# A change to a kernel

A Trainium2 kernel in raw Bass. Each change is traced through the code before it is run; then its result is given, and at the end why.

## The inputs

From the reference program:

~~~python
kernel_name = 'mk_seq_postln_d4_jaxref_r8_6eb67b'
~~~

The reference program's inputs, by name, type and shape:

~~~text
L0_attn_x: float32 [16, 256, 128]
L0_attn_Wq: float32 [128, 128]
L0_attn_bq: float32 [128]
L0_attn_Wk: float32 [128, 128]
L0_attn_bk: float32 [128]
L0_attn_Wv: float32 [128, 128]
L0_attn_bv: float32 [128]
L0_attn_Wo: float32 [128, 128]
L0_attn_bo: float32 [128]
L0_ffn_router_w: float32 [128, 8]
L0_ffn_w1: float32 [8, 128, 512]
L0_ffn_b1: float32 [8, 512]
L0_ffn_w2: float32 [8, 512, 128]
L0_ffn_b2: float32 [8, 128]
L1_attn_W: float32 [384, 128]
L1_attn_b: float32 [384]
L1_ffn_W_r: float32 [128, 128]
L1_ffn_W_k: float32 [128, 128]
L1_ffn_W_v: float32 [128, 128]
L1_ffn_mu_r: float32 [128]
L1_ffn_mu_k: float32 [128]
L2_attn_Wq: float32 [128, 128]
L2_attn_Wk: float32 [128, 128]
L2_attn_Wv: float32 [128, 128]
L2_attn_Wo: float32 [128, 128]
L2_ffn_W_r: float32 [128, 128]
L2_ffn_W_k: float32 [128, 128]
L2_ffn_W_v: float32 [128, 128]
L2_ffn_mu_r: float32 [128]
L2_ffn_mu_k: float32 [128]
L3_attn_W_q: float32 [128, 64]
L3_attn_W_k: float32 [128, 64]
L3_attn_W_v: float32 [128, 64]
L3_attn_W_o: float32 [64, 128]
L3_ffn_gate_w: float32 [16, 128]
L3_ffn_w1: float32 [16, 128, 512]
L3_ffn_w2: float32 [16, 512, 128]
~~~

## The kernel

This version passes the check below. Parts that the changes do not touch are left out, as marked.

~~~python
from contextlib import ExitStack
import numpy as np
import concourse.bass as bass
from concourse import mybir
P = 128
D = 128
SEQS = 16
S = 256
TILES = SEQS * S // P
HEADS = 16
DH = D // HEADS
SLOTS = 4
EPS = 1e-5
E0 = 8
F = 512
FC = F // P
CAP0 = SEQS * S
ROOM0 = CAP0 + S
GROUPS0 = 2 * SEQS + E0 - 1
E3 = 16
CAP3 = 320
# ... lines 22 to 33 left out
class Seq:
    def __init__(self, n, slot, least, turn):
        self.n, self.slot, self.least, self.turn = n, slot, least, turn
    def back(self, k):
        return self.n - (k if isinstance(self.n, int) else min(k, self.least))
def sweep(eng, lags, step, n=SEQS, lead=0):
    def peeled(s):
        step(lambda k: Seq(s - k, (s - k) % SLOTS, s - k, (s - k) // SLOTS) if 0 <= s - k < n else None)
    first = lags - 1 + lead
    full = n - first
    for s in range(first):
        peeled(s)
    with eng.Fori(0, full // SLOTS) as i:
        for c in range(SLOTS):
            s0 = first + c
            step(lambda k: Seq(SLOTS * i + (s0 - k), (s0 - k) % SLOTS, s0 - k,
                               i + (s0 - k) // SLOTS))
    for s in range(first + full // SLOTS * SLOTS, n + lags - 1):
        peeled(s)
def wait(eng, sem, n):
    if isinstance(n, int) and n <= 0:
        return
    eng.wait_ge(sem, n)
# ... lines 57 to 64 stand in the diff
        def sem(name):
            return ctx.enter_context(nc.semaphore(name))
        xg = sb("xg", [P, TILES, D])
        wm = sb("wm", [P, len(MATS), D])
        cv = sb("cv", [P, len(COLS)])
        row1 = sb("row1", [1, len(ROWS) * D])
        rowb = sb("rowb", [P, len(ROWS), D])
        ident = sb("ident", [P, P])
# ... lines 73 to 86 left out
        zero_col = sb("zero_col", [P, 1])
        EM = max(E0, E3)
        NG = GROUPS0 + 1
        LD = 64
        rw0 = sb("rw0", [P, E0])
        rw3 = sb("rw3", [P, E3])
# ... lines 93 to 95 left out
        iota_g = sb("iota_g", [P, NG])
        base0 = sb("base0", [P, 2, E0])
        base3 = sb("base3", [P, 2, E3])
# ... lines 99 to 101 left out
        zt = sb("zt", [P, CAP3])
# ... lines 103 to 119 left out
        scr = nc.dram_tensor("scr", (SLOTS, 2, 3, P, S), BF16).ap()
        def psum(name, shape, dt=F32):
            return ctx.enter_context(nc.psum_tensor(name, shape, dt))
        p0 = psum("p0", [P, 512])
# ... lines 124 to 127 left out
        passed = sem("passed")
# ... lines 129 to 182 left out
        def load_x(sp, q, done, normed):
            sp.wait_ge(ln_x, 2 * normed) if normed else sp.wait_ge(x_in, 16)
            wait_apart(sp, xt_ps, done + q.back(3), passed)
            sp.dma_start(xs[q.slot][:, :, :], xg[:, bass.ds(2 * q.n, 2), :]).then_inc(x_loaded[q.slot], 16)
        def transpose_x(pe, q, done):
            pe.wait_ge(x_loaded[q.slot], 16 * (done // SLOTS + q.turn + 1))
            pe.transpose(p0[:, 0:P], xs[q.slot][:, 0, :], ident[:, :])
            pe.transpose(p0[:, P:S], xs[q.slot][:, 1, :], ident[:, :]).then_inc(xt_ps, 1)
        def copy_xt(act, q, done):
            act.wait_ge(xt_ps, done + q.n + 1)
            nc.scalar.copy(xt[q.slot][:, 1:1 + S], p0[:, 0:S]).then_inc(xt_sb, 1)
        def norm_stats(dve, q, done):
# ... lines 195 to 197 left out
            for t in range(2):
                wait_apart(dve, ln_st, 2 * (done + q.n) + 1 + t, passed)
                nc.vector.bn_aggr(mv[q.slot][:, t, :], st[q.slot][:, t, :]).then_inc(ln_mv, 1)
        def norm_rstd(pool, q, done):
            wait_apart(pool, ln_mv, 2 * (done + q.n + 1), passed)
# ... lines 203 to 213 left out
        def heads_sync(sp, a, g, n):
            def step(at):
                if (q := at(0)):
                    load_x(sp, q, g, n)
                if (q := at(2)):
                    sp.wait_ge(mt_sb, a + q.n + 1)
                    for t in range(2):
                        sp.dma_start(qs[q.slot][48:51, :, t * P:t * P + P],
                                     mt[q.slot % 2][48 * t:48 * t + 48, :]).then_inc(mrows[q.slot], 16)
                if (q := at(0)):
                    sp.wait_ge(part3, a + q.n + 1)
                    for i in range(2):
                        sp.dma_start(scr[q.slot, i].rearrange("t p k -> p t k"),
                                     parts[q.slot % 2][:, :, i, :]).then_inc(to_scr, 16)
                    wait_apart(sp, to_scr, 32 * (a + q.n + 1), passed)
                    wait_apart(sp, ts_ps, 8 * (a + q.back(3)), passed)
                    for i, stack, lists in ((0, qs, ((0, 3), (0, 2), (0, 1))),
                                            (1, ks, ((0, 1), (0, 1), (0, 1), (1, 2), (1, 2), (2, 3)))):
                        at_row = 0
                        for lo, hi in lists:
                            src = scr[q.slot, i, lo:hi].rearrange("t (d h) k -> (t d) h k", h=HEADS)
                            sp.dma_start(stack[q.slot][at_row:at_row + 8 * (hi - lo), :, :],
                                         src).then_inc(stacked[q.slot], 16)
                            at_row += 8 * (hi - lo)
            sweep(sp, 5, step)
        def heads_tensor(pe, a, g, causal, layer):
            def scores_t(q, j):
                b, kt = j // 2, j % 2
                pe.wait_ge(stacked[q.slot], SPLITS * (a // SLOTS + q.turn + 1))
                pe.wait_ge(mrows[q.slot], 32 * (a // SLOTS + q.turn + 1))
                wait(pe, e_sb, 8 * (a + q.n) + j)
                for i in range(4):
                    h = 4 * b + i
                    dst = pt[:, i // 2, (i % 2) * S:(i % 2) * S + S]
# ... lines 248 to 258 left out
            def scores_m(q, j):
                b, qt = j // 2, j % 2
                if j == 0:
                    pe.wait_ge(stacked[q.slot], SPLITS * (a // SLOTS + q.turn + 1))
                wait(pe, ms_max, 8 * (a + q.n) + j)
                for i in range(4):
                    h = 4 * b + i
                    dst = pm[:, i // 2, (i % 2) * S:(i % 2) * S + S]
# ... lines 267 to 290 left out
            def step(at):
                for j in range(8):
# ... lines 293 to 298 left out
                    if j == 0:
                        if (q := at(0)):
                            wait(pe, v_sb, 2 * (a + q.n))
                            wait(pe, ont_sb, a + q.back(3))
                            transpose_x(pe, q, g)
                        if (q := at(2)):
                            wait(pe, res_sb, n_of(layer) + q.back(1))
                            if at(1):
                                pe.wait_ge(qk_sb, 2 * (a + at(1).n + 1))
                            wait_apart(pe, m_parts, 4 * (a + q.n + 1), passed)
# ... lines 309 to 311 left out
                    if j == 1 and (q := at(0)):
# ... lines 313 to 318 left out
                        wait(pe, res_sb, n_of(layer) + q.back(3))
# ... lines 320 to 353 left out
        def heads_scalar(act, a, g, causal):
# ... lines 355 to 361 left out
            def step(at):
                for j in range(8):
# ... lines 364 to 372 left out
                    if j == 0 and (q := at(2)):
                        act.wait_ge(mt_ps, a + q.n + 1)
                        wait(act, ts_ps, 8 * (a + q.back(1)))
                        nc.scalar.copy(mt[q.slot % 2][:, :], p1[0:96, :].bitcast(BF16)[:, 0:P]).then_inc(mt_sb, 1)
                    if j == 2 and (q := at(0)):
                        act.wait_ge(qk_sb, 2 * (a + q.n + 1))
                        wait(act, to_scr, 32 * (a + q.back(1)))
# ... lines 380 to 383 left out
                    if j == 6 and (q := at(3)):
                        act.wait_ge(ont_ps, a + q.n + 1)
                        wait(act, y_ps, a + q.back(1))
                        nc.scalar.copy(ont[q.slot % 2][:, :], p0[:, 0:S]).then_inc(ont_sb, 1)
            sweep(act, 5, step)
        def heads_vector(dve, a, n, causal, layer):
            def row_max(q, j):
                b, qt = j // 2, j % 2
                dve.wait_ge(ms_ps, 8 * (a + q.n) + j + 1)
                if j == 0:
                    wait(dve, m_parts, 4 * (a + q.back(1)))
# ... lines 395 to 398 left out
            def step(at):
                for j in range(8):
                    if (q := at(1)):
                        row_max(q, j)
                    if j == 0 and (q := at(4)):
                        dve.wait_ge(y_ps, a + q.n + 1)
                        wait(dve, ln_x, 2 * (n + q.back(3)))
# ... lines 406 to 410 left out
                        else:
                            nc.vector.tensor_tensor(res[q.slot][:, :, :], y,
                                                    xg[:, bass.ds(2 * q.n, 2), :], ALU.add).then_inc(res_sb, 1)
                        norm_stats(dve, q, n)
                    if j == 1 and (q := at(0)):
                        dve.wait_ge(qk_ps, a + q.n + 1)
                        wait(dve, part3, a + q.back(1))
# ... lines 418 to 428 left out
                        for t in range(2):
                            v = p0[:, t * P:t * P + P].rearrange("p (h d) -> p h d", h=HEADS)
                            dst = va[q.slot][:, t, :, 0:DH]
# ... lines 432 to 434 left out
                            else:
                                nc.vector.tensor_copy(dst, v).then_inc(v_sb, 1)
# ... lines 437 to 457 left out
                if (q := at(1)):
# ... lines 459 to 461 left out
                    wait(dve, mt_ps, a + q.back(1))
# ... lines 463 to 473 left out
        def heads_pool(pool, a, n, layer):
            def step(at):
                if (q := at(4)):
                    norm_rstd(pool, q, n)
                if (q := at(0)):
                    s = q.slot % 2
                    pool.wait_ge(part1, a + q.n + 1)
                    nc.gpsimd.tensor_tensor(rem[s][:, :, :], qk[s][:, :, :], parts[s][:, 0, :, :],
                                            ALU.subtract).then_inc(rest1, 1)
                    pool.wait_ge(part2, a + q.n + 1)
                    nc.gpsimd.tensor_tensor(parts[s][:, 2, :, :], rem[s][:, :, :], parts[s][:, 1, :, :],
                                            ALU.subtract).then_inc(part3, 1)
                if layer == 0 and (q := at(3)):
                    pool.wait_ge(x_in, 16)
                    pool.wait_ge(rows_sb, len(ROWS))
                    wait(pool, res_sb, q.back(3))
                    for t in range(2):
                        ins = nc.gpsimd.tensor_tensor(xb[q.slot][:, t:t + 1, :], xg[:, bass.ds(2 * q.n + t, 1), :],
                                                      row("bo0").unsqueeze(1), ALU.add)
                    ins.then_inc(xb_sb, 1)
            sweep(pool, 5, step)
        pt0, pt1, pm0, pm1, po0, po1 = (b[:, i, :] for b in (pt, pm, po) for i in range(2))
# ... lines 496 to 541 left out
        def single_scalar(act, g):
            def step(at):
                if (q := at(0)):
                    copy_xt(act, q, g)
                if (q := at(1)):
                    s = q.slot % 2
                    act.wait_ge(s1_nb, q.n + 1)
                    wait(act, y1_ps, q.back(1))
                    for t in range(2):
                        nc.scalar.activation(e1[s][:, t, :], pt1[:, t * S:t * S + S], ACT.Exp,
                                             bias=nb1[s][:, t:t + 1], scale=1.0 / D,
                                             accum_out=sum1[s][:, t:t + 1]).then_inc(e1_sb, 1)
            sweep(act, 4, step)
        def single_vector(dve, n):
            def step(at):
# ... lines 557 to 566 left out
                if (q := at(0)):
# ... lines 568 to 572 left out
                    wait(dve, vn_sb, 2 * (q.back(1)))
# ... lines 574 to 589 left out
        def add_x(dve, q, bank):
            nc.vector.tensor_tensor(res[q.slot][:, :, :], bank[:, 0:S].rearrange("p (t d) -> p t d", t=2),
                                    xg[:, bass.ds(2 * q.n, 2), :], ALU.add).then_inc(res_sb, 1)
# ... lines 593 to 602 left out
            def step(at):
                if (q := at(1)):
                    s = q.slot % 2
                    pe.wait_ge(mix_sb, 2 * (a + q.n + 1))
                    wait(pe, r_sb, a + q.n)
                    for t in range(2):
                        last = pe.matmul(p1[:, t * P:t * P + P], mix[s][:, 0, t * P:t * P + P], mat(f"r{layer}"),
                                         start=True, stop=True)
                    last.then_inc(r_ps, 1)
                    wait(pe, kr_sb, a + q.n)
                    pe.matmul(pt0[:, 0:S], mat(f"m{layer}"), mix[s][:, 1, :], start=True, stop=True).then_inc(k_ps, 1)
                if (q := at(0)):
                    wait(pe, xt_sb, g + q.n)
                    transpose_x(pe, q, g)
                if (q := at(2)):
                    pe.wait_ge(ka_sb, a + q.n + 1)
                    wait(pe, gv_sb, a + q.n)
                    for t in range(2):
                        last = pe.matmul(pt1[:, t * P:t * P + P], ka[q.slot % 2][:, t * P:t * P + P],
                                         mat(f"w{layer}"), start=True, stop=True)
                    last.then_inc(vf_ps, 1)
            sweep(pe, 4, step)
        def mixing_scalar(act, a, g):
            def step(at):
                if (q := at(0)):
                    copy_xt(act, q, g)
                if (q := at(1)):
                    act.wait_ge(r_ps, a + q.n + 1)
                    nc.scalar.activation(rs[q.slot][:, :, :], p1[:, 0:S].rearrange("p (t d) -> p t d", t=2),
                                         ACT.Sigmoid).then_inc(r_sb, 1)
                    act.wait_ge(k_ps, a + q.n + 1)
                    wait(act, ka_sb, a + q.back(1))
                    nc.scalar.activation(kr[q.slot % 2][:, :], pt0[:, 0:S], ACT.Relu).then_inc(kr_sb, 1)
            sweep(act, 4, step)
        def mixing_vector(dve, a, g, n, layer):
            def step(at):
                if (q := at(3)):
                    norm_apply(dve, q, n)
                if (q := at(0)):
                    s = q.slot % 2
                    dve.wait_ge(xt_sb, g + q.n + 1)
                    wait(dve, k_ps, a + q.back(1))
# ... lines 645 to 663 left out
        def mixing_pool(pool, a, n):
            def step(at):
                if (q := at(1)):
                    s = q.slot % 2
                    pool.wait_ge(kr_sb, a + q.n + 1)
                    wait(pool, vf_ps, a + q.back(1))
                    nc.gpsimd.tensor_tensor(ka[s][:, :], kr[s][:, :], kr[s][:, :], ALU.mult).then_inc(ka_sb, 1)
                if (q := at(2)):
                    norm_rstd(pool, q, n)
            sweep(pool, 4, step)
        def norm_pool(pool, n, lags, lag):
            def step(at):
                if (q := at(lag)):
                    norm_rstd(pool, q, n)
# ... lines 678 to 698 left out
        def linear_tensor(pe, g, n):
            def step(at):
                if (q := at(2)):
# ... lines 702 to 707 left out
                    pe.matmul(po0[:, LD:2 * LD], am[s][:, 2, :], k1, start=False, stop=True).then_inc(o3_ps, 1)
# ... lines 709 to 725 left out
                if (q := at(2)):
# ... lines 727 to 729 left out
                    pe.transpose(po1[:, 0:P], o3[q.slot % 2][:, :, :].rearrange("p t d -> p (t d)"),
                                 ident[:, :]).then_inc(ot3_ps, 1)
                if (q := at(0)):
# ... lines 733 to 736 left out
                    pe.matmul(p0[0:LD, S:2 * S], wl[:, 2, :], xq, start=True, stop=True).then_inc(t3_ps, 1)
# ... lines 738 to 751 left out
        def linear_scalar(act, g):
            def step(at):
                if (q := at(0)):
                    copy_xt(act, q, g)
                if (q := at(2)):
                    act.wait_ge(ot3_ps, q.n + 1)
                    wait(act, y3_ps, q.back(1))
                    nc.scalar.copy(ot3[q.slot % 2][:, :], po1[:, 0:P]).then_inc(ot3_sb, 1)
                if (q := at(0)):
                    s = q.slot % 2
                    act.wait_ge(t3_ps, q.n + 1)
                    wait(act, a3_ps, q.back(1))
                    nc.scalar.copy(vt3[s][:, :], p0[0:LD, S:2 * S]).then_inc(vt3_sb, 1)
                    act.wait_ge(low_sb, 2 * q.n + 1)
                    wait(act, tok_sb, q.back(1))
                    nc.scalar.activation(elt[s][:, :], lowt[s][:, :], ACT.Exp).then_inc(el_sb, 1)
                    act.wait_ge(low_sb, 2 * q.n + 2)
                    nc.scalar.activation(el[s][:, :], low[s][:, :], ACT.Exp).then_inc(el_sb, 1)
            sweep(act, 4, step)
        def linear_vector(dve, n):
            def step(at):
# ... lines 773 to 796 left out
                if (q := at(0)):
                    s = q.slot % 2
                    dve.wait_ge(t3_ps, q.n + 1)
                    wait(dve, el_sb, 2 * (q.back(1)))
# ... lines 801 to 818 left out
        def load_x_routed(sp, g, n, before, each):
            def step(at):
                if (q := at(0)):
                    wait_apart(sp, scattered[q.slot], before // SLOTS + each * q.turn, passed)
                    load_x(sp, q, g, n)
            sweep(sp, 3, step)
        def load_x_only(sp, lags, g, n):
            def step(at):
                if (q := at(0)):
                    load_x(sp, q, g, n)
# ... lines 829 to 844 left out
        xs0 = nc.dram_tensor("sorted0", (E0 * ROOM0 + 8 * S, D), F32).ap()
        ys0 = nc.dram_tensor("result0", (NG * S, D), F32).ap()
        xs3 = nc.dram_tensor("sorted3", (E3 * CAP3 + SEQS * S, D), F32).ap()
        ys3 = nc.dram_tensor("result3", (E3 * CAP3, D), F32).ap()
# ... lines 849 to 853 left out
        gap_sb, eg_sb, wt_sb, place_sb, zeroed = (sem(s) for s in (
# ... lines 855 to 857 left out
            def step(at):
                if (q := at(0)):
                    wait(pe, xt_sb, g + q.n)
                    transpose_x(pe, q, g)
                if (q := at(1)):
                    pe.wait_ge(sel_sb, a + q.n + 1)
                    pe.wait_ge(seen_sb, a // SEQS + a + q.n + 1)
                    wait(pe, rank_sb, a + q.n)
                    s = sel[q.slot]
                    pe.matmul(pt0[:, 0:E], upto16[:, :], s[:, 0, 0:E], start=True, stop=False)
                    pe.matmul(pt0[:, 0:E], ones16[:, :], seen[q.slot][:, 0:E], start=False, stop=True)
                    pe.matmul(pt0[:, E:2 * E], upto16[:, :], s[:, 1, 0:E], start=True, stop=False)
                    pe.matmul(pt0[:, E:2 * E], ones16[:, :], s[:, 0, 0:E], start=False, stop=False)
                    pe.matmul(pt0[:, E:2 * E], ones16[:, :], seen[q.slot][:, 0:E], start=False,
                              stop=True).then_inc(rank_ps, 1)
                if (q := at(0)):
                    pe.wait_ge(xt_sb, g + q.n + 1)
                    wait(pe, lg_sb, a + q.n)
                    for t in range(2):
                        last = pe.matmul(p1[:, t * E:t * E + E], xt[q.slot][:, 1 + t * P:1 + t * P + P], rw[:, :],
                                         start=True, stop=True)
                    last.then_inc(lg_ps, 1)
            sweep(pe, 3, step)
        def route_scalar(act, a, g, E):
            def step(at):
                if (q := at(0)):
                    copy_xt(act, q, g)
                if (q := at(1)):
                    s = q.slot % 2
                    act.wait_ge(gap_sb, 2 * (a + q.n + 1))
                    nc.scalar.activation(eg[s][:, :, 0:E], gap[s][:, :, 0:E], ACT.Exp).then_inc(eg_sb, 1)
            sweep(act, 3, step)
        def route_vector(dve, a, E, choices, base):
            nc.vector.memset(seen[0][:, :], 0.0).then_inc(seen_sb, 1)
            def step(at):
                if (q := at(0)):
# ... lines 894 to 897 left out
                    wait_apart(dve, lg_sb, k + 1, passed)
                    for t in range(2):
                        nc.vector.max(top[s][:, t, :], lg[s][:, t, 0:E]).then_inc(top_sb, 1)
                    for t in range(2):
                        wait_apart(dve, top_sb, 2 * k + 1 + t, passed)
# ... lines 903 to 921 left out
                if (q := at(1)):
# ... lines 923 to 934 left out
                    if choices == 2:
# ... lines 936 to 944 left out
                        wait(dve, scattered[q.slot], 64 * q.turn)
# ... lines 946 to 960 left out
                        nc.vector.tensor_tensor(weight[:, bass.ds(2 * q.n, 2), 1:2], e2.unsqueeze(2),
                                                weight[:, bass.ds(2 * q.n, 2), 0:1], ALU.mult).then_inc(wt_sb, 1)
                    else:
# ... lines 964 to 974 left out
                        nc.vector.tensor_scalar(keep, pl[s][:, 0, :], float(CAP3), None, ALU.is_le).then_inc(wt_sb, 1)
# ... lines 976 to 985 left out
                        dve.wait_ge(scattered[q.slot], 64 * (SEQS // SLOTS) + 32 * q.turn)
# ... lines 987 to 999 left out
        def route_pool(pool, a, choices, rows):
            def step(at):
                if (q := at(2)):
                    wait_apart(pool, place_sb, a + q.n + 1, passed)
                    for i in range(choices):
                        for t in range(2):
                            pool.indirect_dma_start(
                                out=rows, out_offset=bass.IndirectOffsetOnAxis(ap=place[q.slot][:, i, t:t + 1], axis=0),
                                in_=xs[q.slot][:, t, :], in_offset=None).then_inc(scattered[q.slot], 16)
# ... lines 1009 to 1013 left out
        grp = sb("grp", [P, E0])
        cum = sb("cum", [P, E0])
        past = sb("past", [P, NG, E0])
        spent = sb("spent", [P, NG, E0])
        g_e = sb("g_e", [P, NG])
        g_b = sb("g_b", [P, NG])
        g_j = sb("g_j", [P, NG])
        g_o = sb("g_o", [P, NG])
        g_exp = sb("g_exp", [P, NG], I32)
        g_off = sb("g_off", [P, NG], I32)
        delta = sb("delta", [P, E0])
        ends = sb("ends", [P, E0])
        place_f = sb("place_f", [P, 2 * TILES])
        shift = sb("shift", [P, 2 * TILES, E0])
# ... lines 1028 to 1031 left out
        def list_tensor(pe):
            pe.wait_ge(seen_sb, SEQS + 1)
            pe.wait_ge(lg_sb, SEQS)
            pe.matmul(p1[:, 0:E0], ones16[:, :], seen[0][:, 0:E0], start=True, stop=True).then_inc(count_ps, 1)
        def list_vector(dve):
# ... lines 1037 to 1043 left out
            chain(v.tensor_copy(count_i[:, :], p1[:, 0:E0]))
            chain(v.tensor_scalar(count_f[:, :], p1[:, 0:E0], float(S - 1), None, ALU.add))
# ... lines 1046 to 1048 left out
            chain(v.tensor_tensor_scan(cum[:, :], ones[:, 0:E0], grp[:, :], 0.0, ALU.mult, ALU.add))
            chain(v.tensor_tensor(past[:, :, :], cum[:, :].unsqueeze(1).to_broadcast([P, NG, E0]),
                                  iota_g[:, :].unsqueeze(2).to_broadcast([P, NG, E0]), ALU.is_le))
            chain(v.tensor_reduce(g_e[:, :], past[:, :, :], AX.X, ALU.add))
            chain(v.tensor_tensor(spent[:, :, :], past[:, :, :], grp[:, :].unsqueeze(1).to_broadcast([P, NG, E0]),
# ... lines 1054 to 1059 left out
            chain(v.tensor_scalar(g_j[:, :], g_e[:, :], float(E0 - 1), None, ALU.min))
# ... lines 1061 to 1063 left out
            chain(v.tensor_scalar(ends[:, :], iota_e[:, 0:E0], float(ROOM0), float(ROOM0), ALU.mult, ALU.add))
            flat = places[:, :, :].rearrange("p t c -> p (t c)")
            wide = [P, 2 * TILES, E0]
# ... lines 1067 to 1070 left out
            chain(v.tensor_reduce(moved[:, :], shift[:, :, :], AX.X, ALU.add))
            chain(v.tensor_tensor(flat, place_f[:, :], moved[:, :], ALU.add))
        def list_sync(sp):
            sp.wait_ge(list_sb, LIST)
            for s in scattered:
                sp.wait_ge(s, 64 * SEQS // SLOTS)
            for e in range(E0):
# ... lines 1078 to 1172 stand in the diff
            hb = [pt0, pt1, pm0, pm1]
            def step(at):
                if (q := at(1)):
                    wait(act, yt_ps, a + q.back(1))
# ... lines 1177 to 1186 stand in the diff
                    wait(dve, he_ps, 4 * (a + q.back(1)))
                    nc.vector.tensor_copy(xet[q.slot % 2][:, 0:T], p0[:, 0:T]).then_inc(xet_sb, 1)
                if (q := at(2)):
# ... lines 1190 to 1212 stand in the diff
        part = [sb(f"part{i}", [P, 2, D]) for i in range(2)]
        row_at, wrow_sb, part_sb = (sem(s) for s in ("row_at", "wrow_sb", "part_sb"))
        gathered = [sem(f"gathered{i}") for i in range(SLOTS)]
        def gather_pool(pool, a, n, choices, rows, outs_done, got):
            for s in grp_out:
                pool.wait_ge(s, outs_done // SLOTS)
            def step(at):
                if (q := at(3)):
                    norm_rstd(pool, q, n)
                if (q := at(1)):
                    pool.wait_ge(row_at, a + q.n + 1)
                    wait_apart(pool, res_sb, n + q.back(3), passed)
                    for t in range(2):
                        for i in range(choices):
                            pool.indirect_dma_start(
                                out=yr[q.slot][:, t, i, :], out_offset=None, in_=rows,
                                in_offset=bass.IndirectOffsetOnAxis(ap=at_row[q.slot][:, t, i:i + 1], axis=0)
                            ).then_inc(gathered[q.slot], 16)
            sweep(pool, 5, step)
        def gather_vector(dve, a, n, choices, got):
            def step(at):
                if (q := at(4)):
                    norm_apply(dve, q, n)
                if (q := at(0)):
                    wait(dve, gathered[q.slot], got // SLOTS + 32 * choices * q.turn)
                    nc.vector.tensor_copy(at_row[q.slot][:, :, 0:choices],
                                          places[:, bass.ds(2 * q.n, 2), 0:choices]).then_inc(row_at, 1)
                    nc.vector.tensor_copy(wrow[q.slot][:, :, 0:choices],
                                          weight[:, bass.ds(2 * q.n, 2), 0:choices]).then_inc(wrow_sb, 1)
                if (q := at(2)):
                    dve.wait_ge(wrow_sb, a + q.n + 1)
                    dve.wait_ge(gathered[q.slot], got // SLOTS + 32 * choices * (q.turn + 1))
                    src = xg[:, bass.ds(2 * q.n, 2), :]
                    if choices == 2:
                        for t in range(2):
                            nc.vector.scalar_tensor_tensor(part[q.slot % 2][:, t:t + 1, :], yr[q.slot][:, t, 0:1, :],
                                                           wrow[q.slot][:, t, 0:1], src[:, t:t + 1, :],
                                                           ALU.mult, ALU.add).then_inc(part_sb, 1)
                        dve.wait_ge(part_sb, 2 * (q.n + 1))
                        src = part[q.slot % 2][:, :, :]
                    for t in range(2):
                        last = nc.vector.scalar_tensor_tensor(res[q.slot][:, t:t + 1, :],
                                                              yr[q.slot][:, t, choices - 1:choices, :],
                                                              wrow[q.slot][:, t, choices - 1:choices],
                                                              src[:, t:t + 1, :], ALU.mult, ALU.add)
                    last.then_inc(res_sb, 1)
                    norm_stats(dve, q, n)
            sweep(dve, 5, step)
        def store_out(sp, n):
            def step(at):
                if (q := at(4)):
                    sp.wait_ge(ln_x, 2 * (n + q.n + 1))
                    sp.dma_start(out[bass.ds(2 * q.n, 2)].rearrange("t p d -> p t d"),
                                 xg[:, bass.ds(2 * q.n, 2), :]).then_inc(out_done, 16)
            sweep(sp, 5, step)
            sp.wait_ge(out_done, 16 * SEQS)
        N = SEQS
# ... lines 1270 to 1272 left out
        def _(sp):
            sp.dma_start(xg[:, :, :], x.rearrange("t p d -> p t d")).then_inc(x_in, 16)
            sp.dma_start(wm[:, :, :], mats.rearrange("p (m d) -> p m d", d=D)).then_inc(w_in, 16)
            sp.dma_start(cv[:, :], cols).then_inc(w_in, 16)
            sp.dma_start(row1[:, :], rows).then_inc(w_in, 16)
            sp.dma_start(rw0[:, :], router0).then_inc(w_in, 16)
            sp.dma_start(rw3[:, :], gate).then_inc(w_in, 16)
            sp.dma_start(wl[:, :, :], w_l3.rearrange("p (m d) -> p m d", d=LD)).then_inc(w_in, 16)
            for t in range(2):
                sp.dma_start(wo[t * LD:t * LD + LD, :], wo_l3).then_inc(w_in, 16)
            sp.wait_ge(consts, CONSTS)
            sp.dma_start(xs3[0:E3 * CAP3, :].rearrange("n d -> (n d)").rearrange("(e p k) -> p e k", p=P, e=E3),
                         zt[:, :].unsqueeze(1).to_broadcast([P, E3, CAP3])).then_inc(zeroed, 16)
            sp.dma_start(xs0[E0 * ROOM0:E0 * ROOM0 + 8 * S, :].rearrange("(e p r) d -> p e (r d)", p=P, e=8),
                         zt[:, 0:2 * D].unsqueeze(1).to_broadcast([P, 8, 2 * D])).then_inc(zeroed, 16)
            heads_sync(sp, 0, 0, 0)
            load_x_routed(sp, N, N, 0, 64)
            list_sync(sp)
            experts_sync(sp, 0, True)
            load_x_only(sp, 4, 2 * N, 2 * N)
            load_x_only(sp, 4, 3 * N, 3 * N)
            heads_sync(sp, N, 4 * N, 4 * N)
            load_x_only(sp, 4, 5 * N, 5 * N)
            load_x_only(sp, 4, 6 * N, 6 * N)
            load_x_routed(sp, 7 * N, 7 * N, 64 * N, 32)
            experts_sync(sp, NG, False)
            store_out(sp, 7 * N)
        @block.tensor
        def _(pe):
            pe.wait_ge(w_in, W_IN)
            pe.wait_ge(consts, CONSTS)
            pe.wait_ge(consts_v, CONSTS_V)
            pe.matmul(po0[:, 0:3 * D], ones[0:1, :], row1[:, :], start=True, stop=True).then_inc(rows_ps, 1)
            pe.wait_ge(rows_sb, len(ROWS))
# ... lines 1307 to 1320 stand in the diff
            route_scalar(act, 0, N, E0)
            experts_scalar(act, 0, S, NG, True)
            single_scalar(act, 2 * N)
            mixing_scalar(act, 0, 3 * N)
            heads_scalar(act, N, 4 * N, True)
            mixing_scalar(act, N, 5 * N)
            linear_scalar(act, 6 * N)
            route_scalar(act, N, 7 * N, E3)
            experts_scalar(act, NG, CAP3, E3, False)
        @block.vector
        def _(dve):
# ... lines 1332 to 1338 left out
            dve.wait_ge(rows_ps, 1)
            for i in range(len(ROWS)):
                nc.vector.tensor_copy(rowb[:, i, :], po0[:, i * D:i * D + D]).then_inc(rows_sb, 1)
            dve.wait_ge(rows_sb, len(ROWS))
            dve.wait_ge(consts_v, CONSTS_V)
            dve.wait_ge(x_in, 16)
# ... lines 1345 to 1351 stand in the diff
            heads_vector(dve, N, 4 * N, True, 2)
            mixing_vector(dve, N, 5 * N, 5 * N, 2)
# ... lines 1354 to 1360 stand in the diff
            g = nc.gpsimd
            for t, v in ((ident, 0.0), (ones, 1.0), (upto, 1.0), (hide_k, 0.0), (hide_q, 0.0), (half, -0.5),
                         (zt, 0.0), (zero_col, 0.0), (ones16, 1.0), (upto16, 1.0), (ident16, 0.0)):
                g.memset(t[tuple([slice(None)] * len(t.shape))], v).then_inc(cleared, 1)
            for i in range(SLOTS):
                g.memset(ks[i][:, :, :], 1.0).then_inc(cleared, 1)
            pool.wait_ge(cleared, 11 + SLOTS)
            for t in (ident, ident16):
# ... lines 1369 to 1379 left out
            g.iota(iota_g[:, :], [[1, NG]], base=0, channel_multiplier=0, **ig).then_inc(consts, 1)
            g.iota(dump[:, :], [[P, TILES]], base=DUMP, channel_multiplier=1, **ig).then_inc(consts, 1)
            g.iota(base0[:, :, :], [[0, 2], [ROOM0, E0]], base=-1, channel_multiplier=0, **ig).then_inc(consts, 1)
            g.iota(base3[:, :, :], [[0, 2], [CAP3, E3]], base=-1, channel_multiplier=0, **ig).then_inc(consts, 1)
            heads_pool(pool, 0, 0, 0)
            route_pool(pool, 0, 2, xs0)
            gather_pool(pool, 0, N, 2, ys0, 16 * NG, 0)
            norm_pool(pool, 2 * N, 4, 2)
            mixing_pool(pool, 0, 3 * N)
            heads_pool(pool, N, 4 * N, 2)
# ... lines 1390 to 1398 stand in the diff
    from concourse import mybir as _mybir
    from concourse.bass_utils import run_bass_kernel_spmd as _run
    a = {k: _np.asarray(v) for k, v in inputs.items()}
    def turned(w):
        return w.T
    def by_dim(w):
# ... lines 1405 to 1410 stand in the diff
            turned(w1[0:D]), turned(w1[D:2 * D]), turned(w1[2 * D:3 * D]),
            turned(a["L1_ffn_W_r"]), turned(a["L1_ffn_W_k"]), turned(a["L1_ffn_W_v"]),
            by_dim(a["L2_attn_Wq"]), by_dim(a["L2_attn_Wk"]), turned(a["L2_attn_Wv"]), turned(a["L2_attn_Wo"]),
            turned(a["L2_ffn_W_r"]), turned(a["L2_ffn_W_k"]), turned(a["L2_ffn_W_v"])]
    cols = [col_by_dim(a["L0_attn_bq"]), col_by_dim(a["L0_attn_bk"]), b1[0:D], b1[D:2 * D],
            a["L1_ffn_mu_r"], a["L1_ffn_mu_k"], a["L2_ffn_mu_r"], a["L2_ffn_mu_k"]]
    laid = {
        "x": a["L0_attn_x"].reshape(TILES, P, D),
        "mats": _np.concatenate(mats, axis=1),
# ... lines 1420 to 1434 stand in the diff
    for name in _INS:
        v = _np.ascontiguousarray(laid[name])
        arrays[f"in_{name}"] = v
        args.append(nc.dram_tensor(f"in_{name}", v.shape, _mybir.dt.from_np(v.dtype), kind="ExternalInput").ap())
    args.append(nc.dram_tensor("out_x", (TILES, P, D), F32, kind="ExternalOutput").ap())
    post_norm_stack(nc, *args)
    r = _run(nc, [arrays], core_ids=[0])
    return r.results[0]["out_x"].reshape(SEQS, S, D)
~~~

## The check

Each version is built for the chip and then run in the instruction-level simulator with its race detector on. The run must end, and the outputs must be finite and agree with the reference within bounds. A version can fail by a data race, a semaphore race, a deadlock, NaN or inf, wrong values, a read of memory that it has not written, or a refusal by the build. The simulator fills memory that was never written with NaN and refuses most reads of bytes that still belong to an earlier tile. The race detector takes semaphore waits and drains, with what follows from them, as order. Queue order serves between TensorE's matmuls and transposes, except in the row-tile case below; on another engine it does not order a compute instruction's write after an earlier compute instruction's read, whatever the distance. It also counts as data races, when nothing orders them, two engines on one PSUM bank and 32-partition quadrant, reads included; two matmuls from different row tiles of one tiling mode into one bank and quadrant; and two Pool instructions in which different Q7 cores both read or both write the same 16 partitions, the cores being counted from each operand's start partition. A wait on an engine's compute instruction covers its earlier compute instructions. Most reads of SBUF or PSUM bytes last written under another tensor's name are refused, padding included.

## Change 1, to the kernel above

~~~diff
--- before.py
+++ after.py
@@ -57,8 +57,8 @@
 def wait_apart(eng, sem, n, passed):
     wait(eng, sem, n)
     eng.sem_inc(passed, 1)
-def post_norm_stack(nc, x, mats, cols, rows, router0, w1_0, b1_0, w2_0, b2_0,
-                    w_l3, wo_l3, gate, w1_3, w2_3, out):
+def post_norm_stack(nc, x, mats, cols, rows, router0, pack0,
+                    w_l3, wo_l3, gate, pack3, out):
     with ExitStack() as ctx:
         def sb(name, shape, dt=F32, at=ctx):
             return at.enter_context(nc.sbuf_tensor(name, shape, dt))
@@ -1078,95 +1078,77 @@
                 c = sp.value_load(count_i[0:1, e:e + 1], min_val=0, max_val=CAP0)
                 sp.dma_start(xs0[bass.ds(c + e * ROOM0, S), :].rearrange("(p r) d -> p (r d)", p=P),
                              zt[:, 0:2 * D]).then_inc(tails, 16)
-        we1 = [sb(f"we1_{i}", [P, F]) for i in range(SLOTS)]
-        we2 = [sb(f"we2_{i}", [P, FC, D]) for i in range(SLOTS)]
-        be1 = [sb(f"be1_{i}", [P, FC]) for i in range(SLOTS)]
-        be2 = [sb(f"be2_{i}", [P, 1]) for i in range(SLOTS)]
-        xe = [sb(f"xe{i}", [P, 3, D]) for i in range(SLOTS)]
+        W2_AT, B1_AT, B2_AT = F, F + FC * D, F + FC * D + FC
+        we = [sb(f"we{i}", [P, B2_AT + 1]) for i in range(SLOTS)]
+        xe = [sb(f"xe{i}", [P, 4, D]) for i in range(SLOTS)]
         xet = [sb(f"xet{i}", [P, CAP3]) for i in range(2)]
         he = [sb(f"he{i}", [P, FC, CAP3]) for i in range(2)]
         yt = [sb(f"yt{i}", [P, CAP3]) for i in range(2)]
-        ye = [sb(f"ye{i}", [P, 3, D]) for i in range(SLOTS)]
+        ye = [sb(f"ye{i}", [P, 4, D]) for i in range(SLOTS)]
         xet_ps, xet_sb, he_ps, he_sb, yt_ps, yt_sb, ye_ps, ye_sb = (sem(s) for s in (
             "xet_ps", "xet_sb", "he_ps", "he_sb", "yt_ps", "yt_sb", "ye_ps", "ye_sb"))
         grp_in = [sem(f"grp_in{i}") for i in range(SLOTS)]
         grp_out = [sem(f"grp_out{i}") for i in range(SLOTS)]
+        IN = 16 * 2
         def pieces(T):
-            return [(i, min(P, T - i * P)) for i in range(-(-T // P))]
-        IN0 = 16 * 5
-        IN3 = 16 * 4
+            k = next(k for k in range(1, T) if T % k == 0 and T // k <= P)
+            return k, T // k
         def experts_sync(sp, a, first):
             if first:
                 sp.wait_ge(tails, 16 * E0)
-                sp.wait_ge(zeroed, 32)
             else:
                 for s in scattered:
                     sp.wait_ge(s, (64 + 32) * SEQS // SLOTS)
-                sp.wait_ge(zeroed, 32)
-            offs = {}
+            sp.wait_ge(zeroed, 32)
+            T = S if first else CAP3
+            k, m = pieces(T)
+            rows_in, rows_out = (xs0, ys0) if first else (xs3, ys3)
+            packed, width = (pack0, B2_AT + 1) if first else (pack3, B1_AT)
             def step(at):
                 if (q := at(0)):
                     wait_apart(sp, yt_ps, a + q.back(3), passed)
                     if first:
                         e = sp.value_load(g_exp[0:1, bass.ds(q.n, 1)], min_val=0, max_val=E0 - 1)
                         r = sp.value_load(g_off[0:1, bass.ds(q.n, 1)], min_val=0, max_val=E0 * ROOM0 + 7 * S)
-                        sp.dma_start(xe[q.slot][:, 0:2, :], xs0[bass.ds(r, S), :].rearrange("(t p) d -> p t d", p=P)
-                                     ).then_inc(grp_in[q.slot], 16)
-                        sp.dma_start(we1[q.slot][:, :], w1_0[bass.ds(e, 1)].rearrange("e d f -> d (e f)")
-                                     ).then_inc(grp_in[q.slot], 16)
-                        sp.dma_start(we2[q.slot][:, :, :], w2_0[bass.ds(e, 1)].rearrange("e (c f) d -> f (e c) d", c=FC)
-                                     ).then_inc(grp_in[q.slot], 16)
-                        sp.dma_start(be1[q.slot][:, :], b1_0[bass.ds(e, 1)].rearrange("e f c -> f (e c)")
-                                     ).then_inc(grp_in[q.slot], 16)
-                        sp.dma_start(be2[q.slot][:, :], b2_0[bass.ds(e, 1)].rearrange("e d o -> d (e o)")
-                                     ).then_inc(grp_in[q.slot], 16)
                     else:
-                        src = xs3[bass.ds(q.n * CAP3, CAP3), :]
-                        sp.dma_start(xe[q.slot][:, 0:2, :], src[0:2 * P, :].rearrange("(t p) d -> p t d", p=P)
-                                     ).then_inc(grp_in[q.slot], 16)
-                        sp.dma_start(xe[q.slot][0:CAP3 - 2 * P, 2, :], src[2 * P:CAP3, :]).then_inc(grp_in[q.slot], 16)
-                        sp.dma_start(we1[q.slot][:, :], w1_3[bass.ds(q.n, 1)].rearrange("e d f -> d (e f)")
-                                     ).then_inc(grp_in[q.slot], 16)
-                        sp.dma_start(we2[q.slot][:, :, :], w2_3[bass.ds(q.n, 1)].rearrange("e (c f) d -> f (e c) d", c=FC)
-                                     ).then_inc(grp_in[q.slot], 16)
-                if (q := at(3)):
+                        e, r = q.n, q.n * CAP3
+                    sp.dma_start(xe[q.slot][0:m, 0:k, :], rows_in[bass.ds(r, T), :].rearrange("(p t) d -> p t d", t=k)
+                                 ).then_inc(grp_in[q.slot], 16)
+                    sp.dma_start(we[q.slot][:, 0:width], packed[bass.ds(e, 1)].rearrange("e p w -> p (e w)")
+                                 ).then_inc(grp_in[q.slot], 16)
+                if (q := at(5)):
                     wait_apart(sp, ye_sb, a + q.n + 1, passed)
-                    if first:
-                        sp.dma_start(ys0[bass.ds(q.n * S, S), :].rearrange("(t p) d -> p t d", p=P), ye[q.slot][:, 0:2, :]
-                                     ).then_inc(grp_out[q.slot], 16)
-                    else:
-                        dst = ys3[bass.ds(q.n * CAP3, CAP3), :]
-                        sp.dma_start(dst[0:2 * P, :].rearrange("(t p) d -> p t d", p=P), ye[q.slot][:, 0:2, :]
-                                     ).then_inc(grp_out[q.slot], 16)
-                        sp.dma_start(dst[2 * P:CAP3, :], ye[q.slot][0:CAP3 - 2 * P, 2, :]).then_inc(grp_out[q.slot], 16)
-            sweep(sp, 4, step, NG if first else E3)
-        def experts_tensor(pe, a, T, n, loads, loaded):
+                    sp.dma_start(rows_out[bass.ds(q.n * T, T), :].rearrange("(p t) d -> p t d", t=k),
+                                 ye[q.slot][0:m, 0:k, :]).then_inc(grp_out[q.slot], 16)
+            sweep(sp, 6, step, NG if first else E3)
+        def experts_tensor(pe, a, T, n):
             hb = [pt0, pt1, pm0, pm1]
+            k, m = pieces(T)
             def step(at):
                 if (q := at(0)):
                     wait(pe, xet_sb, a + q.n)
-                    pe.wait_ge(grp_in[q.slot], loaded // SLOTS + loads * (q.turn + 1))
-                    for i, m in pieces(T):
-                        last = pe.transpose(p0[:, i * P:i * P + m], xe[q.slot][0:m, i, :], ident[0:m, 0:m])
+                    pe.wait_ge(grp_in[q.slot], IN * (a // SLOTS + q.turn + 1))
+                    for i in range(k):
+                        last = pe.transpose(p0[:, i * m:i * m + m], xe[q.slot][0:m, i, :], ident[0:m, 0:m])
                     last.then_inc(xet_ps, 1)
                 if (q := at(1)):
                     pe.wait_ge(xet_sb, a + q.n + 1)
                     for c in range(FC):
                         wait(pe, he_sb, 4 * (a + q.back(1)) + c + 1)
-                        pe.matmul(hb[c][:, 0:T], we1[q.slot][:, c * P:c * P + P], xet[q.slot % 2][:, 0:T],
+                        pe.matmul(hb[c][:, 0:T], we[q.slot][:, c * P:c * P + P], xet[q.slot % 2][:, 0:T],
                                   start=True, stop=True).then_inc(he_ps, 1)
                 if (q := at(2)):
                     wait(pe, yt_sb, a + q.n)
                     pe.wait_ge(he_sb, 4 * (a + q.n + 1))
                     for c in range(FC):
-                        last = pe.matmul(po0[:, 0:T], we2[q.slot][:, c, :], he[q.slot % 2][:, c, 0:T],
-                                         start=(c == 0), stop=(c == FC - 1))
+                        last = pe.matmul(po0[:, 0:T], we[q.slot][:, W2_AT + c * D:W2_AT + c * D + D],
+                                         he[q.slot % 2][:, c, 0:T], start=(c == 0), stop=(c == FC - 1))
                     last.then_inc(yt_ps, 1)
                 if (q := at(3)):
                     pe.wait_ge(yt_sb, a + q.n + 1)
                     wait(pe, ye_sb, a + q.n)
-                    for i, m in pieces(T):
-                        last = pe.transpose(po1[0:m, i * P:i * P + P], yt[q.slot % 2][:, i * P:i * P + m], ident[:, :])
+                    for i in range(k):
+                        last = pe.transpose(po1[0:m, i * D:i * D + D], yt[q.slot % 2][:, i * m:i * m + m], ident[:, :])
                     last.then_inc(ye_ps, 1)
             sweep(pe, 4, step, n)
         def experts_scalar(act, a, T, n, biased):
@@ -1177,10 +1159,11 @@
                     for c in range(FC):
                         act.wait_ge(he_ps, 4 * (a + q.n) + c + 1)
                         nc.scalar.activation(he[q.slot % 2][:, c, 0:T], hb[c][:, 0:T], ACT.Gelu_apprx_tanh,
-                                             bias=be1[q.slot][:, c:c + 1] if biased else zero_col[:, :]
+                                             bias=we[q.slot][:, B1_AT + c:B1_AT + c + 1] if biased else zero_col[:, :]
                                              ).then_inc(he_sb, 1)
             sweep(act, 4, step, n)
-        def experts_vector(dve, a, T, n, biased, outs, out0):
+        def experts_vector(dve, a, T, n, biased):
+            k, m = pieces(T)
             def step(at):
                 if (q := at(0)):
                     dve.wait_ge(xet_ps, a + q.n + 1)
@@ -1190,23 +1173,16 @@
                     dve.wait_ge(yt_ps, a + q.n + 1)
                     wait(dve, ye_ps, a + q.back(1))
                     if biased:
-                        nc.vector.tensor_scalar(yt[q.slot % 2][:, 0:T], po0[:, 0:T], be2[q.slot][:, :], None,
-                                                ALU.add).then_inc(yt_sb, 1)
+                        nc.vector.tensor_scalar(yt[q.slot % 2][:, 0:T], po0[:, 0:T], we[q.slot][:, B2_AT:B2_AT + 1],
+                                                None, ALU.add).then_inc(yt_sb, 1)
                     else:
                         nc.vector.tensor_copy(yt[q.slot % 2][:, 0:T], po0[:, 0:T]).then_inc(yt_sb, 1)
                 if (q := at(3)):
                     dve.wait_ge(ye_ps, a + q.n + 1)
-                    wait(dve, grp_out[q.slot], out0 // SLOTS + outs * q.turn)
-                    whole = T // P
-                    nc.vector.tensor_copy(ye[q.slot][:, 0:whole, :],
-                                          po1[:, 0:whole * P].rearrange("p (t d) -> p t d", t=whole)
-                                          ).then_inc(ye_most if T % P else ye_sb, 1)
-                    if T % P:
-                        dve.wait_ge(ye_most, q.n + 1)
-                        nc.vector.tensor_copy(ye[q.slot][0:T % P, whole, :],
-                                              po1[0:T % P, whole * P:whole * P + P]).then_inc(ye_sb, 1)
+                    wait(dve, grp_out[q.slot], 16 * (a // SLOTS + q.turn))
+                    nc.vector.tensor_copy(ye[q.slot][0:m, 0:k, :],
+                                          po1[0:m, 0:k * D].rearrange("p (t d) -> p t d", t=k)).then_inc(ye_sb, 1)
             sweep(dve, 4, step, n)
-        ye_most = sem("ye_most")
         at_row = [sb(f"at_row{i}", [P, 2, 2], U32) for i in range(SLOTS)]
         wrow = [sb(f"wrow{i}", [P, 2, 2]) for i in range(SLOTS)]
         yr = [sb(f"yr{i}", [P, 2, 2, D]) for i in range(SLOTS)]
@@ -1307,14 +1283,14 @@
             heads_tensor(pe, 0, 0, False, 0)
             route_tensor(pe, 0, N, E0, rw0)
             list_tensor(pe)
-            experts_tensor(pe, 0, S, NG, IN0, 0)
+            experts_tensor(pe, 0, S, NG)
             single_tensor(pe, 2 * N, 2 * N)
             mixing_tensor(pe, 0, 3 * N, 1)
             heads_tensor(pe, N, 4 * N, True, 2)
             mixing_tensor(pe, N, 5 * N, 2)
             linear_tensor(pe, 6 * N, 6 * N)
             route_tensor(pe, N, 7 * N, E3, rw3)
-            experts_tensor(pe, NG, CAP3, E3, IN3, IN0 * NG)
+            experts_tensor(pe, NG, CAP3, E3)
         @block.scalar
         def _(act):
             heads_scalar(act, 0, 0, False)
@@ -1345,7 +1321,7 @@
             heads_vector(dve, 0, 0, False, 0)
             route_vector(dve, 0, E0, 2, base0)
             list_vector(dve)
-            experts_vector(dve, 0, S, NG, True, 16, 0)
+            experts_vector(dve, 0, S, NG, True)
             gather_vector(dve, 0, N, 2, 0)
             single_vector(dve, 2 * N)
             mixing_vector(dve, 0, 3 * N, 3 * N, 1)
@@ -1354,7 +1330,7 @@
             linear_vector(dve, 6 * N)
             dve.wait_ge(wt_sb, 5 * N)
             route_vector(dve, N, E3, 1, base3)
-            experts_vector(dve, NG, CAP3, E3, False, 32, 16 * NG)
+            experts_vector(dve, NG, CAP3, E3, False)
             gather_vector(dve, N, 7 * N, 1, 64 * N)
         @block.gpsimd
         def _(pool):
@@ -1390,9 +1366,8 @@
             mixing_pool(pool, N, 5 * N)
             norm_pool(pool, 6 * N, 4, 2)
             route_pool(pool, N, 1, xs3)
-            gather_pool(pool, N, 7 * N, 1, ys3, 16 * NG + 32 * E3, 64 * N)
-_INS = ["x", "mats", "cols", "rows", "router0", "w1_0", "b1_0", "w2_0", "b2_0", "w_l3", "wo_l3", "gate",
-        "w1_3", "w2_3"]
+            gather_pool(pool, N, 7 * N, 1, ys3, 16 * (NG + E3), 64 * N)
+_INS = ["x", "mats", "cols", "rows", "router0", "pack0", "w_l3", "wo_l3", "gate", "pack3"]
 def kernel(**inputs):
     import numpy as _np
     import concourse.bacc as _bacc
@@ -1405,6 +1380,8 @@
         return w.reshape(HEADS, DH, D).transpose(1, 0, 2).reshape(D, D).T
     def col_by_dim(b):
         return b.reshape(HEADS, DH).T.reshape(D)
+    def by_chunk(w):
+        return w.reshape(-1, FC, P, D).transpose(0, 2, 1, 3).reshape(-1, P, FC * D)
     w1 = a["L1_attn_W"]
     b1 = a["L1_attn_b"]
     mats = [by_dim(a["L0_attn_Wq"]), by_dim(a["L0_attn_Wk"]), turned(a["L0_attn_Wv"]), turned(a["L0_attn_Wo"]),
@@ -1420,15 +1397,13 @@
         "cols": _np.stack(cols, axis=1),
         "rows": _np.concatenate([a["L0_attn_bv"], a["L0_attn_bo"], b1[2 * D:3 * D]]).reshape(1, 3 * D),
         "router0": a["L0_ffn_router_w"],
-        "w1_0": a["L0_ffn_w1"],
-        "b1_0": a["L0_ffn_b1"].reshape(E0, FC, P).transpose(0, 2, 1),
-        "w2_0": a["L0_ffn_w2"],
-        "b2_0": a["L0_ffn_b2"].reshape(E0, D, 1),
+        "pack0": _np.concatenate([a["L0_ffn_w1"], by_chunk(a["L0_ffn_w2"]),
+                                  a["L0_ffn_b1"].reshape(E0, FC, P).transpose(0, 2, 1),
+                                  a["L0_ffn_b2"].reshape(E0, D, 1)], axis=2),
         "w_l3": _np.concatenate([a["L3_attn_W_q"], a["L3_attn_W_k"], a["L3_attn_W_v"]], axis=1),
         "wo_l3": a["L3_attn_W_o"],
         "gate": a["L3_ffn_gate_w"].T,
-        "w1_3": a["L3_ffn_w1"],
-        "w2_3": a["L3_ffn_w2"],
+        "pack3": _np.concatenate([a["L3_ffn_w1"], by_chunk(a["L3_ffn_w2"])], axis=2),
     }
     nc = _bacc.Bacc("TRN2", target_bir_lowering=False, num_devices=1)
     arrays, args = {}, []
~~~

### Trace

1. The hunks in order.
- The signature replaces eight expert arrays with `pack0` and `pack3`.
- `we1/we2/be1/be2` become one `we[slot]` of width F + FC*D + FC + 1 = 1029 fp32. `xe` and `ye` grow from 3 to 4 chunks.
- `pieces(T)` now gives equal chunks (k, m).
- `experts_sync` issues two loads per group on `grp_in`, and one store on `grp_out` at lag 5 instead of lag 3. The sweep has 6 lags instead of 4.
- `experts_tensor`, `experts_scalar` and `experts_vector` read slices of `we`. `ye_most` and the second `ye` copy go.
- `gather_pool` gets a new total. The host packs the arrays.

2. Chunks. For T = 256, k = 1 gives 256 > 128, so k = 2 and m = 128. For T = 320, k = 2 gives 160 and 3 does not divide, so k = 4 and m = 80. Row r + p*k + t sits in `xe[p, t]`, and transpose i = t puts it in column i*80 + p of `p0`. The last column is 319, inside the bank. `yt[..., i*m:i*m+m]` goes back to `po1[0:80, i*D:i*D+D]`, 4*128 = 512 fp32, exactly one 2 KiB bank. `ye[p, t]` is stored to row p*k + t. The input and output mappings agree, so group order is kept.

3. Packing. `by_chunk` turns (E, F, D) into (E, FC, P, D), then (E, P, FC, D), flat FC*D. `W2_AT + c*D` with partition f is w2[c*128 + f, :], the layout the old `f (e c) d` load produced. b1 is (E, P, FC) at column 1024 and b2 is at column 1028. Both `_np.concatenate` calls join along axis 2 with equal leading dims. `pack3` has width 1024 = `B1_AT`, and the unbiased run never reads columns 1024 onwards. The values hold.

4. Semaphore counts. IN = 32, two DMAs of 16 per group. NG = 39 + 1 = 40, so a slot sees 10 groups and `grp_in` ends at 320. The second call waits from 32*(40//4 + 1) = 352, which is right. `grp_out` per slot is 160, then 16*4 more gives 224. `gather_pool` waits 16*40//4 = 160 and 16*56//4 = 224, matching exactly.

5. Does the lag-5 store deadlock with the `ye` wait? DVE at group 4 (its step 7) waits `grp_out[0] >= 16`. That store is issued in sync step 5, after the load of group 5, which waits `yt_ps >= 2`, then `ye_sb >= 1`. Neither needs group 4's `ye`. In general `ye` of g needs sync step g+1, whose load wait needs yt up to group g-3 and whose earlier `ye` wait is for g-4. The chain always points to smaller numbers, so it runs.

6. Slot reuse of `we`. The load of group n overwrites `we[n % 4]`, last used by group n-4. The guard is `wait_apart(sp, yt_ps, a + q.back(3), passed)`, that is `yt_ps >= n-3`: the W2 matmuls of group n-4 are complete. Readers of group n-4 are the W1 matmul on PE (an earlier PE instruction, covered), the Gelu bias on ACT (PE waits `he_sb >= 4*(n-4+1)` before the W2 matmul, covered), the W2 matmul itself (covered), and the bias on DVE: `nc.vector.tensor_scalar(yt..., po0..., we[q.slot][:, B2_AT:B2_AT + 1], ...)`.

7. Is that last read ordered before the load? DVE starts it after `dve.wait_ge(yt_ps, a + q.n + 1)`, which for group n-4 is the same value n-3 that releases the sync engine. Both are released by one increment. The tensor_scalar's completion increments `yt_sb`, which sync never waits on. Sync knows DVE only through `ye_sb`.

8. First reuse by hand, a = 0. In sync step 4, at(0) is group 4 in slot 0, waiting `yt_ps >= 1`. at(5) first yields a group in step 5, and in step 5 it comes after at(0). So before the load of group 4 sync has executed no `ye_sb` wait at all in this call. `yt_ps` reaches 1 when group 0's W2 matmuls finish; then the DMA writes `we0[:, 0:1029]`, column 1028 included, while DVE may still read `we0[:, 1028:1029]` for group 0.

9. Middle trip, n = 20. The last `ye_sb` wait before the load is in step 19, at(5) = group 14, `ye_sb >= 15`. DVE runs, per step s, yt of s-2 and then ye of s-3. ye of 14 falls in step 17, whose yt is group 15. So DVE is covered up to yt of 15. The load of group 20 overwrites slot 0, whose previous owner is group 16, whose bias read is in DVE step 18: not covered. Could PE carry it? PE before yt of 16 does `wait(pe, yt_sb, a + q.n)` = 16, covering groups 0 to 15 only. Again one group short. Last trip n = 39: the same, with group 35 uncovered.

10. What did the old lines do? The store at lag 3 in step n-1 was group n-4, waiting `ye_sb >= n-3`, before the load of n in step n. ye of n-4 comes after yt of n-4 on DVE, so the wait covered `be2`. Moving the store to lag 5 removed exactly that cover. No other wait between the two sync lines replaces it; `passed` is only incremented there.

11. Other slot buffers. `xe` of n-4 is read by PE transposes earlier than its yt, covered by `yt_ps`. `ye` is written after the `grp_out` wait and stored after `ye_sb`; covered. In the second call nothing reads B2, so the fault lies in the forty groups of the first call.

12. Legality and space. The DVE scalar is a [128, 1] fp32 SBUF column and po0 is its one PSUM tensor, which is allowed. The transposes of `xe` with m = 80 use `ident[0:80, 0:80]`, fp32. Weights shrink slightly into one tensor, while `xe` and `ye` add 512 bytes * 8 = 4 KiB per partition; the total cannot be formed from the printed lines.

13. Weighing. Values, counts, shapes and progress close. One access pair stays open: the DMA write of `we[slot]` column 1028 for group n against the DVE read of it for group n-4, both released by the same `yt_ps` increment. No wait orders them on any schedule from n = 4 onward, so a detector that goes by ordering should meet it in the first expert layer. A wrong bias could follow only if the DMA lands early, which its roughly 2 µs latency makes unlikely. The forecast is a data race on `we`.

Verdict before the run: it fails with a data race (chance of passing: 5 in 100).

### Result

The version failed with a data race.

~~~text
RaceCondition: Single-core race (core 0)
WRITE(we0) without proper synchronization with prior op READ(we0) which is DVE instruction #892, but this WRITE is only synchronized with DVE instructions through #890. The current op is SDMA packets on HWDGE queue of SP (qSPDynamicHW) engines 0,1,2,3,4,5,6,7,8,9,10,11,12,13,14,15 (#268 on engine 0).
Prior Instruction I-10713 : DVE TensorScalarPtr wait:S[yt_ps]>=1 out=[dt.float32@yt0_set:[[320, 128], [1, 256]]] in=[dt.float32@po_set:[[1024, 128], [1, 256]], dt.float32@we0_set+1028:[[1029, 128], [1, 1]]] op0=AluOpType.add reverse0=False op1=AluOpType.bypass reverse1=False apply_transpose=False is_tensor_scalar_addr=False is_scalar_tensor_tensor=False is_tensor_tensor_scan=False negate_second_output=False  update:S[yt_sb]++1
Current Instruction I-698 :  SP DMACopy out=[dt.float32@we0_set:[[1029, 128], [1, 1029]], R64[SP_bcreg0_lo:SP_bcreg0_hi]] in=[dt.float32@in_pack0_set:R[SP_tmp_696][[1029, 128], [1, 1029]], R64[SP_bcreg0_lo:SP_bcreg0_hi]] queue=qSPDynamicHW mode=Copy oob_is_err=True cce_op=AluOpType.bypass single_packet=False ant_dge_precooked=True  update:S[grp_in0]+=16
~~~

## Trying a fix

Steps 7 and 8 found this: DVE #892, I-10713, reads `we0` column 1028 after `yt_ps>=1`, the same count that releases SP's load I-698. The load must wait for that read's own completion; `yt_sb` supplies it and keeps the store at lag 5.

~~~diff
--- before.py
+++ after.py
@@ -1107,5 +1107,5 @@
             def step(at):
                 if (q := at(0)):
-                    wait_apart(sp, yt_ps, a + q.back(3), passed)
+                    wait_apart(sp, yt_sb, a + q.back(3), passed)
                     if first:
                         e = sp.value_load(g_exp[0:1, bass.ds(q.n, 1)], min_val=0, max_val=E0 - 1)
~~~

`yt_sb >= a + n - 3` covers the bias read of group n-4 and, through DVE's `yt_ps` wait, all PE and ACT readers. Both branches of `experts_vector` increment it once per group, so 40 carries into the second call. DVE reaches that increment in step n-2, which needs loads only up to group n-2, so progress holds. A second fault hidden behind the first, in the new chunks or left-out lines, is the remaining risk, and a modest one. Chance of passing: 89 in 100.

The patched version passed the check.

The run confirms that waiting on `yt_sb` closes the race and that progress holds in both calls; the patched version was not run on a chip. It cures the fault. It gives up the overlap of the reload with DVE's last pass over `po0`. In the second call that pass is a plain copy that reads no `we`, so the order there is more than needed. The store at lag 3 would also cover the read, but would undo part of the change.

## Why change 1 failed

The rule is that a count which releases a reader does not show that the reader has finished. The message applies it, and the architecture page of the Trainium skill calls unsynced concurrent access a real hazard. Before the change the lag-3 store's `ye_sb` wait protected `be2`, one step ahead of each reload. A chip could add another expert's bias if DVE lags the load; not run.

The trace in hindsight. The forecast was right. Steps 7 and 8 decided it, and the message names their pair; the failing run stopped there, so it did not show the middle and last trips of step 9.

Step 1, "eight expert arrays": six (`w1_0`, `b1_0`, `w2_0`, `b2_0`, `w1_3`, `w2_3`).

Step 5, "The chain always points to smaller numbers": not at every link, since sync step g+1 is not the last that `ye` of g needs. While group g+3 exists, PE transposes g+3 first, so the load in sync step g+3 is needed. It waits for yt of g-1, so progress holds.

Step 7, "Sync knows DVE only through `ye_sb`": PE's waits on `xet_sb` and `yt_sb` also carry DVE's order to sync through `yt_ps`. The message's "through #890" fits this, and that order stops short of the bias read.

Step 12, "Weights shrink slightly": 512 + 512 + 4 + 1 = 1029 fp32 before and after; the printed lines do not show any padding between tensors.

Step 13, "roughly 2 µs latency": the DMA page of the Trainium skill puts most of that in the receipt after the last byte; HWDGE's first byte takes about 0.6 µs.

The patched version's pass settles the doubts on values, counts and space.

To carry over. When a wait moves, as with a store's lag, or separate buffers merge into one slot, list every engine that reads the slot and check that the reload is ordered after each reader's completion, directly or through other waits. The increment that released a reader does not give that order.
